# The high part of each later batch's input is rounded on the scalar engine from the staged input tile, replacing the casting DMA; semaphores and slots rearranged to suit

A Trainium2 kernel in raw Bass, reviewed for correctness before it was run.

## The reference

~~~python
import numpy as np
import jax
import jax.numpy as jnp
def _softmax(x, axis=-1):
    return jax.nn.softmax(x, axis=axis)
def _gelu(x):
    return jax.nn.gelu(x, approximate=True)
def _silu(x):
    return jax.nn.silu(x)
def _sigmoid(x):
    return jax.nn.sigmoid(x)
def _layernorm(x, axis=-1, eps=1e-05):
    m = jnp.mean(x, axis=axis, keepdims=True)
    v = jnp.var(x, axis=axis, keepdims=True)
    return (x - m) / jnp.sqrt(v + eps)
def _scatter_add(tgt, idx, src, axis=0):
    return tgt.at[idx].add(src)
def _segment_sum(src, seg, n):
    return jax.ops.segment_sum(src, seg, n)
kernel_name = 'mk_adaln_ffn_d2_seqx_r4_f29fa9'
def setup_inputs(seed: int=0):
    np.random.seed(seed)
    _w = jnp.asarray
    def _rec_inputs():
        import jax
        import jax.numpy as jnp
        _rk = jax.random.key(seed)
        x = -7.109e-05 + 0.9999 * jax.random.normal(jax.random.fold_in(_rk, 1), (8, 256, 1024), jnp.float32)
        _lenS = 256 - jax.random.randint(jax.random.fold_in(_rk, 7), (8,), 0, max(1, 256 // 4) + 1, jnp.int32)
        _lenS2 = 256 - jax.random.randint(jax.random.fold_in(_rk, 8), (8,), 0, max(1, 256 // 4) + 1, jnp.int32)
        condB_thresholds = jax.random.uniform(jax.random.fold_in(_rk, 11), (8,), jnp.float32, 0.0, 1.82799)
        condB_deltas = jax.random.uniform(jax.random.fold_in(_rk, 12), (8,), jnp.float32, 0.0, 0.0232459)
        condB_zeropoints = jax.random.uniform(jax.random.fold_in(_rk, 13), (8,), jnp.float32, 0.0, 243)
        itok_B_0_2 = jax.random.randint(jax.random.fold_in(_rk, 14), (8,), 0, 3, jnp.int32)
        return (x, condB_thresholds, condB_deltas, condB_zeropoints, itok_B_0_2)
    x, condB_thresholds, condB_deltas, condB_zeropoints, itok_B_0_2 = _rec_inputs()
    def _L0_cond_setup():
        import jax, jax.numpy as jnp
        import numpy as np
        N_LEVELS = 64
        key = jax.random.key(seed)
        k1, k2, k3, k4 = jax.random.split(key, 4)
        x = jax.random.normal(k1, (4, 1024, 1024), dtype=jnp.float32)
        G = 4
        thresholds = jnp.sort(jax.random.uniform(k2, (G,), minval=0.2, maxval=3.0))[::-1].astype(jnp.float32)
        deltas = (jax.random.uniform(k3, (G,)) * 0.02 + 0.005).astype(jnp.float32)
        zero_points = jnp.round(jax.random.uniform(k4, (G,)) * (N_LEVELS - 1)).astype(jnp.float32)
        return {'x': x, 'thresholds': thresholds, 'deltas': deltas, 'zero_points': zero_points}
    _L0_cond_all = _L0_cond_setup()
    _L0_cond_in = {k: v for k, v in _L0_cond_all.items() if k in ()}
    del _L0_cond_all
    def _L0_ffn_setup():
        import jax, jax.numpy as jnp
        import numpy as np
        LORA_SCALE = 16.0 / jnp.sqrt(16.0)
        TOP_K = 2
        key = jax.random.key(seed)
        k1, k2, k3, k4 = jax.random.split(key, 4)
        B_, S, D, O, E, R = (4, 512, 1024, 1024, 4, 16)
        x = jax.random.normal(k1, (B_, S, D), dtype=jnp.float32)
        router_w = jax.random.normal(k2, (E, D), dtype=jnp.float32) * 0.02
        A = jax.random.normal(k3, (E, R, D), dtype=jnp.float32) * 0.02
        B = jax.random.normal(k4, (O,), dtype=jnp.float32)
        B = jax.random.normal(k4, (E, O, R), dtype=jnp.float32) * 0.02
        return {'x': x, 'router_w': router_w, 'A': A, 'B': B}
    _L0_ffn_all = _L0_ffn_setup()
    _L0_ffn_in = {k: v for k, v in _L0_ffn_all.items() if k in ('router_w', 'A', 'B')}
    del _L0_ffn_all
    def _L1_cond_setup():
        import jax, jax.numpy as jnp
        import numpy as np
        B, S, D_IN, D_OUT = (4, 512, 1024, 1024)
        R, NUM_LABELERS = (32, 5)
        LORA_SCALING = 16 / 32
        key = jax.random.key(seed)
        k1, k2, k3, k4, k5 = jax.random.split(key, 5)
        x = jax.random.normal(k1, (B, S, D_IN), dtype=jnp.float32)
        labeler_index = jax.random.randint(k2, (B,), 0, NUM_LABELERS, dtype=jnp.int64)
        W = jax.random.normal(k3, (D_OUT, D_IN), dtype=jnp.float32) * 0.02
        lora_A = jax.random.normal(k4, (NUM_LABELERS, D_IN, R), dtype=jnp.float32) * 0.02
        lora_B_w = jax.random.normal(k5, (D_OUT, R), dtype=jnp.float32) * 0.02
        return {'x': x, 'labeler_index': labeler_index, 'W': W, 'lora_A': lora_A, 'lora_B_w': lora_B_w}
    _L1_cond_all = _L1_cond_setup()
    _L1_cond_in = {k: v for k, v in _L1_cond_all.items() if k in ('W', 'lora_A', 'lora_B_w')}
    del _L1_cond_all
    def _L1_ffn_setup():
        import jax, jax.numpy as jnp
        import numpy as np
        B, T, D_IN, D_OUT = (8, 512, 1024, 1024)
        N_LORAS, RANK = (16, 32)
        SCALING = 1.0
        key = jax.random.key(seed)
        ks = jax.random.split(key, 8)
        std = 1.0 / D_IN ** 0.5
        x = jax.random.normal(ks[0], (B, T, D_IN), dtype=jnp.float32)
        idx = jax.random.randint(ks[1], (B,), 0, N_LORAS)
        gate = jax.nn.one_hot(idx, N_LORAS, dtype=jnp.float32)
        kernel = jax.random.normal(ks[2], (D_IN, D_OUT), dtype=jnp.float32) * std
        bias = jnp.zeros((D_OUT,), dtype=jnp.float32)
        lora_A = jax.random.normal(ks[3], (N_LORAS, RANK, D_IN), dtype=jnp.float32) * std
        lora_B = jax.random.normal(ks[4], (N_LORAS, D_OUT, RANK), dtype=jnp.float32) * 0.01
        lora_A_shared = jax.random.normal(ks[5], (RANK, D_IN), dtype=jnp.float32) * std
        lora_B_shared = jax.random.normal(ks[6], (D_OUT, RANK), dtype=jnp.float32) * 0.01
        return {'x': x, 'gate': gate, 'kernel': kernel, 'bias': bias, 'lora_A': lora_A, 'lora_B': lora_B, 'lora_A_shared': lora_A_shared, 'lora_B_shared': lora_B_shared}
    _L1_ffn_all = _L1_ffn_setup()
    _L1_ffn_in = {k: v for k, v in _L1_ffn_all.items() if k in ('gate', 'kernel', 'bias', 'lora_A', 'lora_B', 'lora_A_shared', 'lora_B_shared')}
    del _L1_ffn_all
    return {'x': x, 'condB_thresholds': condB_thresholds, 'condB_deltas': condB_deltas, 'condB_zeropoints': condB_zeropoints, 'itok_B_0_2': itok_B_0_2, 'L0_ffn_router_w': _L0_ffn_in['router_w'], 'L0_ffn_A': _L0_ffn_in['A'], 'L0_ffn_B': _L0_ffn_in['B'], 'L1_cond_W': _L1_cond_in['W'], 'L1_cond_lora_A': _L1_cond_in['lora_A'], 'L1_cond_lora_B_w': _L1_cond_in['lora_B_w'], 'L1_ffn_gate': _L1_ffn_in['gate'], 'L1_ffn_kernel': _L1_ffn_in['kernel'], 'L1_ffn_bias': _L1_ffn_in['bias'], 'L1_ffn_lora_A': _L1_ffn_in['lora_A'], 'L1_ffn_lora_B': _L1_ffn_in['lora_B'], 'L1_ffn_lora_A_shared': _L1_ffn_in['lora_A_shared'], 'L1_ffn_lora_B_shared': _L1_ffn_in['lora_B_shared']}
def reference(x, condB_thresholds, condB_deltas, condB_zeropoints, itok_B_0_2, L0_ffn_router_w, L0_ffn_A, L0_ffn_B, L1_cond_W, L1_cond_lora_A, L1_cond_lora_B_w, L1_ffn_gate, L1_ffn_kernel, L1_ffn_bias, L1_ffn_lora_A, L1_ffn_lora_B, L1_ffn_lora_A_shared, L1_ffn_lora_B_shared):
    import jax
    import jax.numpy as jnp
    def _L0_cond_ref(x, thresholds, deltas, zero_points):
        import jax, jax.numpy as jnp
        import numpy as np
        N_LEVELS = 64
        G = thresholds.shape[0]
        gi = jnp.sum(jnp.abs(x)[..., None] <= thresholds, axis=-1)
        idx = jnp.minimum(gi, G - 1)
        d = deltas[idx]
        zp = zero_points[idx]
        x_quant = jnp.clip(jnp.round(x / d) + zp, 0, N_LEVELS - 1)
        x_dequant = (x_quant - zp) * d
        return jnp.where(gi == G, jnp.float32(0), x_dequant)
    def _L0_ffn_ref(x, router_w, A, B):
        import jax, jax.numpy as jnp
        import numpy as np
        LORA_SCALE = 16.0 / jnp.sqrt(16.0)
        TOP_K = 2
        D = x.shape[-1]
        flat = x.reshape(-1, D)
        logits = flat @ router_w.T
        topk_vals, topk_idx = jax.lax.top_k(logits, TOP_K)
        sparse = jnp.full_like(logits, -jnp.inf)
        rows = jnp.arange(logits.shape[0])[:, None]
        sparse = sparse.at[rows, topk_idx].set(topk_vals)
        gates = jax.nn.softmax(sparse, axis=-1)
        mid = jnp.einsum('tf,erf->ter', flat, A)
        all_deltas = jnp.einsum('ter,eor->teo', mid, B) * LORA_SCALE
        delta = jnp.einsum('te,teo->to', gates, all_deltas)
        return delta.reshape(*x.shape[:-1], -1)
    def _L1_cond_ref(x, labeler_index, W, lora_A, lora_B_w):
        import jax, jax.numpy as jnp
        import numpy as np
        B, S, D_IN, D_OUT = (4, 512, 1024, 1024)
        R, NUM_LABELERS = (32, 5)
        LORA_SCALING = 16 / 32
        base = jnp.einsum('bsi,oi->bso', x, W)
        labelers_A = lora_A[labeler_index]
        low = jnp.einsum('bsi,bir->bsr', x, labelers_A)
        delta = jnp.einsum('bsr,or->bso', low, lora_B_w) * LORA_SCALING
        return base + delta
    def _L1_ffn_ref(x, gate, kernel, bias, lora_A, lora_B, lora_A_shared, lora_B_shared):
        import jax, jax.numpy as jnp
        import numpy as np
        B, T, D_IN, D_OUT = (8, 512, 1024, 1024)
        N_LORAS, RANK = (16, 32)
        SCALING = 1.0
        base_out = jnp.matmul(x, kernel) + bias
        b = gate.shape[0]
        x_flat = x.reshape(b, -1, x.shape[-1])
        A_eff = jnp.einsum('bn,nri->bri', gate, lora_A)
        B_eff = jnp.einsum('bn,nor->bor', gate, lora_B)
        Ax = jnp.einsum('bri,bti->btr', A_eff, x_flat)
        delta_flat = jnp.einsum('bor,btr->bto', B_eff, Ax)
        Ax_s = jnp.einsum('ri,bti->btr', lora_A_shared, x_flat)
        delta_flat = delta_flat + jnp.einsum('or,btr->bto', lora_B_shared, Ax_s)
        delta = delta_flat.reshape(x.shape[:-1] + (kernel.shape[-1],))
        return base_out + (SCALING * delta).astype(base_out.dtype)
    x = x + _L0_ffn_ref(_L0_cond_ref(x, condB_thresholds, condB_deltas, condB_zeropoints), L0_ffn_router_w, L0_ffn_A, L0_ffn_B)
    x = x + _L1_ffn_ref(_L1_cond_ref(x, itok_B_0_2, L1_cond_W, L1_cond_lora_A, L1_cond_lora_B_w), L1_ffn_gate, L1_ffn_kernel, L1_ffn_bias, L1_ffn_lora_A, L1_ffn_lora_B, L1_ffn_lora_A_shared, L1_ffn_lora_B_shared)
    return x
_drawn_inputs = setup_inputs
def setup_inputs(seed=0):
    import zlib
    import numpy as np
    out = dict(_drawn_inputs(seed))
    spreads = {'L1_ffn_bias': (0.0, 0.1)}
    factors = {'L1_cond_lora_A': 2.748,
     'L1_cond_lora_B_w': 2.745,
     'L1_ffn_lora_A': 2.753,
     'L1_ffn_lora_B': 2.755,
     'L1_ffn_lora_A_shared': 2.772,
     'L1_ffn_lora_B_shared': 2.782}
    for name, (base, spread) in spreads.items():
        noise = np.random.default_rng([zlib.crc32(name.encode()), seed]).standard_normal(out[name].shape)
        drawn = base * np.exp(spread * noise) if base else spread * noise
        out[name] = jnp.asarray(drawn.astype(out[name].dtype))
    for name, factor in factors.items():
        out[name] = (out[name] * factor).astype(out[name].dtype)
    return out
~~~

## The kernel before

This version passed the check below.

Parts that the change does not touch are left out, as marked.

~~~python
import numpy as np
import concourse.bass as bass
from concourse import mybir
F32 = mybir.dt.float32
F32R = mybir.dt.float32r
I16 = mybir.dt.int16
I32 = mybir.dt.int32
U8 = mybir.dt.uint8
ALU = mybir.AluOpType
ACT = mybir.ActivationFunctionType
AX = mybir.AxisListType.X
P = 128
BATCH = 8
TOK = 256
TT = TOK // P
D = 1024
KT = D // P
G = 8
E, R0 = 4, 16
ER = E * R0
RT = ER + E
R = 32
NL = 16
RG = P // NL
NG = R // RG
LAB = 5
HALF = D // 2
HALVES = 2
STEPS = HALVES * KT
BG = P // R
LEVELS = 63.0
TOP_K = 2.0
ZSLOTS = 4
KPARTS = 4
WARM, WARMUPS = 256, 7
LORA0 = 4.0
LORA1 = 0.5
def build(nc, a, out_t, itok):
# ... lines 39 to 55 left out
    xq, _ = place("xq", [P, 2, KT, TOK], F32)
    xs, xs_at = place("xs", [P, KT, TOK], F32)
    ost, ost_at = place("ost", [P, TT, D], F32)
    x_hi, x_hi_at = place("x_hi", [P, 2, KT, TOK], F32R)
    x_lo, x_lo_at = place("x_lo", [P, 2, KT, TOK], F32R)
    ub, ub_at = place("ub", [P, 2, KT, 2 * R], F32)
# ... lines 62 to 115 left out
    t_dram = nc.dram_tensor("t_dram", (R, BATCH, D), F32).ap()
    u_dram = nc.dram_tensor("u_dram", (BATCH, P, KT, R), F32).ap()
    bank = [nc.alloc_psum_tensor(f"bank{i}", [P, HALF], F32)[:] for i in range(8)]
    obank, sbank, cols = bank[0:4], bank[4:6], bank[0:6]
    zbank, midbank = bank[6], bank[7]
    vbank, cbank = [midbank, zbank], midbank
    kfirst = [obank[1], obank[2], obank[3], sbank[1], zbank, obank[0]]
    tbank = [midbank, zbank]
    ubank = [(obank[3] if i == 1 else sbank[0])[:, 0:BATCH * R] for i in range(KT)]
    kbank = [[kfirst[o % len(kfirst)] for o in range(KT)], [zbank if o == KT - 2 else sbank[1] for o in range(KT)]]
    mgbank = midbank[:, HALF // 2:HALF]
    sem = nc.alloc_semaphore
    bdmask_in, ident_in, before_in, ab_in, bw_in, itok_in, alt_in, ra_in = (
        sem(n) for n in ("bdmask_in", "ident_in", "before_in", "ab_in", "bw_in", "itok_in", "alt_in", "ra_in"))
    lb_in = [sem(f"lb_in{g}") for g in range(NG)]
    xq_in = [sem("xq_in0"), sem("xq_in1")]
    k2_in, w_in, bet_in = sem("k2_in"), [sem("w_in0"), sem("w_in1")], sem("bet_in")
    bias_in, x_done = sem("bias_in"), sem("x_done")
    ones_made, bias_hi_made, bias_made, taken = sem("ones_made"), sem("bias_hi_made"), sem("bias_made"), sem("taken")
    lora_in = [sem(f"lora_in{g}") for g in range(NG)]
    small_in, warm_made = sem("small_in"), sem("warm_made")
    k_part_in = [sem(f"k_part_in{i}") for i in range(KPARTS)]
    ab_hi_made, ab_lo_made = sem("ab_hi_made"), sem("ab_lo_made")
    xs_in, z_read = sem("xs_in"), sem("z_read")
    u_stored = [sem("u_stored0"), sem("u_stored1")]
    ub_in = [sem("ub_in0"), sem("ub_in1")]
    tb_in = [sem("tb_in0"), sem("tb_in1")]
    t_stored = [sem(f"t_stored{g}") for g in range(NG)]
    x_first_in = sem("x_first_in")
    out_stored = [sem("out_stored0"), sem("out_stored1")]
    ident_made = sem("ident_made")
    tables, table_step, gmix_made = sem("tables"), sem("table_step"), sem("gmix_made")
    afull, afree, afree_late, tfull = sem("afull"), sem("afree"), sem("afree_late"), sem("tfull")
    cfull, cbd_made = sem("cfull"), sem("cbd_made")
    kp_read = sem("kp_read")
    vfull, v_lo_made, v_made, v_copied = sem("vfull"), sem("v_lo_made"), sem("v_made"), sem("v_copied")
    bwp_padded, bwp_hi_made, bwp_made = sem("bwp_padded"), sem("bwp_hi_made"), sem("bwp_made")
    t_made = sem("t_made")
    kfull, k_sum, kp_hi_made, kp_lo_made = sem("kfull"), sem("k_sum"), sem("kp_hi_made"), sem("kp_lo_made")
    w_hi_made, w_lo_made = sem("w_hi_made"), sem("w_lo_made")
    ufull, u_made = sem("ufull"), sem("u_made")
    ofull, p_hi_made, ofree = sem("ofull"), sem("p_hi_made"), sem("ofree")
    abs_made, levels_made, raised = sem("abs_made"), sem("levels_made"), sem("raised")
    valued, begun, masked, merged = sem("valued"), sem("begun"), sem("masked"), sem("merged")
    mid_made, gate_step, gap_made, exp_made = sem("mid_made"), sem("gate_step"), sem("gap_made"), sem("exp_made")
    gates_made = sem("gates_made")
    mg_made, mgt_full, mgt_made = sem("mg_made"), sem("mgt_full"), sem("mgt_made")
    x_hi_made, x_lo_made, x_hi_in, x_neg_made, x_lo_in = (
        sem(n) for n in ("x_hi_made", "x_lo_made", "x_hi_in", "x_neg_made", "x_lo_in"))
    bet_hi_made, bet_lo_made, bpfull, bp_made = sem("bet_hi_made"), sem("bet_lo_made"), sem("bpfull"), sem("bp_made")
    bp_lo_made, bp_copied = sem("bp_lo_made"), sem("bp_copied")
    mg_zeroed = sem("mg_zeroed")
    bufull, bu_made = sem("bufull"), sem("bu_made")
    zfull, zt_made = sem("zfull"), sem("zt_made")
    XPARTS = 2
    XK = KT // XPARTS
    RING = len(obank)
    CRING = len(cols)
    TILES = TT * HALVES
    AHEAD = 2
    LAGS = [(2, 4, 5, 6, 7, 9), (2, 3, 3, 4, 4, 5), (3, 4, 4, 5, 6, 8), (3, 6, 6, 7, 8, 10), (2, 5, 5, 6, 8, 9), (2, 3, 3, 3, 4, 5), (1, 2, 2, 4, 4, 5), (2, 2, 3, 3, 4, 6)]
    TAKEN = [0, 1, 0, 2, 2, 2, 1, 1, 1, 1, 1, 1, 1, 1, 1, 1, 1, 2]
    ORDER = [(c, g) for c in range(BATCH) for g in range(G)]
    SLOTS = STEPS + BATCH * KT
    LAST = STEPS + BATCH * KT - 8
    rest, room = len(ORDER) - AHEAD - sum(TAKEN), LAST + 1 - len(TAKEN)
    TAKEN += [(i + 1) * rest // room - i * rest // room for i in range(room)]
    TAKEN += [0] * (SLOTS - len(TAKEN))
    starts = [AHEAD + sum(TAKEN[:i]) for i in range(SLOTS + 1)]
    GROUPS = [ORDER[starts[i]:starts[i + 1]] for i in range(SLOTS)] + [[]]
    DONE = [max([-1] + [i for i in range(SLOTS) if (c, G - 1) in GROUPS[i]]) for c in range(BATCH)]
    MID, RANK, EXP, GATE, TURN, OUT = {}, {}, {}, {}, {}, {}
    for c, d in enumerate(DONE):
        mid_at, rank_at, exp_at, gate_at, turn_at, out_at = LAGS[c]
        MID[d + mid_at], RANK[d + rank_at], EXP[d + exp_at], GATE[d + gate_at], TURN[d + turn_at] = c, c, c, c, c
        OUT[d + out_at if c < ZSLOTS else max(d + out_at, STEPS + (c - ZSLOTS + 1) * KT)] = c
    OUT = {c: at for at, c in OUT.items()}
    OUT_AT = OUT
    OUT = {at: c for c, at in OUT_AT.items()}
    XAT, ZAT = (2, 4), 4
    V_AT = (4, 10)
    AB_PARTS = [(0, slice(0, D)), (1, slice(0, HALF)), (1, slice(HALF, D))]
    LOADS = STEPS - 2
    TLAG = 3
    def step_of(m):
        return m if m < KT else m + 2
    def load_of(n):
        return n if n < KT else 2 * KT - 1 - n if n < KT + 2 else n - 2
    def tile_of(n):
        return n if n < KT else STEPS - 1 - n
    def side(n):
        return n % 2 if n < KT else (n + 1) % 2
    def former(m):
        return {KT: KT - 1, KT + 1: KT - 2}.get(m, m - 2)
    ZEND = [max(b * KT - 1, OUT_AT[b] - STEPS, 1) for b in range(BATCH)]
    CLOSE = [max(b * KT + 1, ZEND[b] + 1) for b in range(BATCH)]
    LAG = 3
    TAKE = [max(2 * q + 1, CLOSE[q // TILES]) + LAG for q in range(BATCH * TILES)]
    def slot(b, j):
        return STEPS + b * KT + j
    HOMES = [[0, 1, 2, 3]]
    for c in range(1, BATCH):
        first, second, third, fourth = HOMES[-1]
        HOMES.append([third, fourth, second, first])
    def acc(c):
        return HOMES[c][0]
    def turn(c, g):
        return HOMES[c][0 if g == 0 else 1 + (g - 1) % 3]
    def group(g):
        return slice(G - 1 - g, G - g)
    x_v, w_v, k_v = a["xt"], a["w"], a["k"]
    KO = KT // KPARTS
    with nc.allow_non_contiguous_dma(reason="rows of 1 KB and small constants"), nc.Block() as block:
        @block.gpsimd
        def _(pool):
            def quant_input(c):
                if c == 1:
                    pool.wait_ge(w_in[0], 16 * 2)
                if c >= 2:
                    pool.wait_ge(levels_made, (c - 1) * G)
                    pool.wait_ge(abs_made, c - 1)
                pool.dma_start(xq[:, c % 2], x_v[c]).then_inc(xq_in[c % 2], 16)
            def x_split(c):
                if c == 1:
                    pool.wait_ge(ofull, STEPS)
                else:
                    pool.wait_ge(x_done, c - 1)
                pool.dma_start(x_hi[:, c % 2], x_v[c]).then_inc(x_hi_in, 16)
                for p in range(XPARTS):
                    part = slice(p * XK, (p + 1) * XK)
                    pool.wait_ge(x_neg_made, (c - 1) * XPARTS + p + 1)
                    pool.dma_start(x_lo[:, c % 2, part], x_v[c][:, part], accum_op=ALU.add).then_inc(x_lo_in, 16)
            for c in range(1, 4):
                quant_input(c)
            for c in range(1, BATCH):
                x_split(c)
                if c + 3 < BATCH:
                    quant_input(c + 3)
        @block.sync
        def _(sp):
            sp.dma_start(small, a["small"]).then_inc(small_in, 16)
            sp.dma_start(itok_sb, itok).then_inc(itok_in, 16)
            for g in range(NG):
                sp.dma_start(la[:, g], a["la"][:, g]).then_inc(lora_in[g], 16)
            sp.dma_start(bw, a["bw"]).then_inc(bw_in, 16)
            sp.dma_start(ab_raw, a["ab"]).then_inc(ab_in, 16)
            sp.dma_start(wst[0], w_v[0]).then_inc(w_in[0], 16)
            for i in range(KPARTS):
                sp.dma_start(kst[:, i * KO:(i + 1) * KO], k_v[0, :, i * KO:(i + 1) * KO]).then_inc(k_part_in[i], 16)
            sp.dma_start(ident_raw, a["ident"]).then_inc(ident_in, 16)
            sp.dma_start(bdmask, a["bdmask"]).then_inc(bdmask_in, 16)
            sp.dma_start(xq[:, 0], x_v[0]).then_inc(x_first_in, 16)
            sp.dma_start(wst[1], w_v[1]).then_inc(w_in[1], 16)
            sp.wait_ge(itok_in, 16)
            label = [sp.value_load(itok_sb[0:1, b:b + 1], min_val=0, max_val=LAB - 1) for b in range(BATCH)]
            for b in range(BATCH):
                sp.dma_start(alt[b % BG * R:(b % BG + 1) * R, b // BG],
                             a["alt"][bass.ds(label[b], 1)].rearrange("o r i -> (o r) i")).then_inc(alt_in, 16)
            for g in range(NG):
                sp.dma_start(lb[:, g], a["lb"][:, g]).then_inc(lb_in[g], 16)
            sp.dma_start(before, a["before"]).then_inc(before_in, 16)
            sp.dma_start(ra, a["ra"]).then_inc(ra_in, 16)
            def table_rows(g):
                sp.wait_ge(t_made, HALVES * (g + 1))
                at = g // 2 * 2 * R
                sp.dma_start(t_dram[g * RG:(g + 1) * RG].rearrange("r b d -> (r b) d"), tst[at:at + 2 * R, g % 2]).then_inc(t_stored[g], 16)
            def adapters(b):
                s = b % 2
                sp.dma_start(ub[:, s, :, 0:R], u_dram[b]).then_inc(ub_in[s], 16)
                sp.dma_start(ub[:, s, :, R:2 * R], a["al"][bass.ds(label[b], 1)].rearrange("o p k r -> p (o k) r")).then_inc(ub_in[s], 16)
            def rows(b):
                sp.dma_start(tb[0:R, b % 2], t_dram[:, b]).then_inc(tb_in[b % 2], 16)
            def u_store(i):
                sp.wait_ge(u_made, i + 1)
                sp.dma_start(u_dram[:, :, i].rearrange("b p r -> p b r"), ust[:, i % 2].rearrange("p (b r) -> p b r", b=BATCH)).then_inc(u_stored[i % 2], 16)
            for m in range(2, LOADS):
                n = step_of(m)
                sp.wait_ge(w_hi_made, former(m) + 1)
                sp.wait_ge(w_lo_made, former(m) + 1)
                sp.wait_ge(ufull, min(former(m) + 1, KT))
                sp.dma_start(wst[side(n)], w_v[tile_of(n)]).then_inc(w_in[side(n)], 16)
                if m == 2:
                    sp.wait_ge(kp_hi_made, KT)
                    sp.wait_ge(kp_lo_made, KT)
                    sp.dma_start(kst, k_v[1]).then_inc(k2_in, 16)
                if m - 2 < KT:
                    u_store(m - 2)
                if 0 <= m - TLAG < NG:
                    table_rows(m - TLAG)
                if m == KT + 2:
                    for g in range(NG):
                        sp.wait_ge(t_stored[g], 16)
                    sp.wait_ge(kfull, HALVES * KT)
                    for s in range(2):
                        rows(s)
                    sp.dma_start(bias_raw, a["bias"]).then_inc(bias_in, 16)
            for s in range(2):
                sp.wait_ge(u_stored[s], 16 * KT // 2)
            sp.wait_ge(w_hi_made, LOADS - 1)
            sp.wait_ge(w_lo_made, LOADS - 1)
            sp.dma_start(bet, a["bet"]).then_inc(bet_in, 16)
            sp.wait_ge(w_hi_made, LOADS)
            sp.wait_ge(w_lo_made, LOADS)
            for b in range(2):
                adapters(b)
            sp.wait_ge(ofull, STEPS)
            sp.dma_start(xs, x_v[0]).then_inc(xs_in, 16)
            def xs_load(b):
                sp.wait_ge(x_lo_made, XPARTS)
                sp.wait_ge(z_read, b)
                sp.dma_start(xs, x_v[b]).then_inc(xs_in, 16)
                if b + 1 < BATCH:
                    adapters(b + 1)
            xs_load(1)
            for b in range(BATCH):
                if b + 2 < BATCH:
                    xs_load(b + 2)
                for t in range(TT):
                    if b + 1 < BATCH:
                        sp.wait_ge(taken, b * TILES + (t + 1) * HALVES)
                        sp.dma_start(out_t[b, t], ost[:, t]).then_inc(out_stored[t], 16)
                    else:
                        for h in range(HALVES):
                            at = slice(h * HALF, (h + 1) * HALF)
                            sp.wait_ge(taken, b * TILES + t * HALVES + h + 1)
                            sp.dma_start(out_t[b, t, :, at], ost[:, t, at]).then_inc(out_stored[t], 16)
                if b + 2 < BATCH:
                    sp.wait_ge(ofull, STEPS + (b + 1) * TILES)
                    rows(b + 2)
            for t in range(TT):
                sp.wait_ge(out_stored[t], 16 * (BATCH - 1 + HALVES))
        @block.scalar
        def _(act):
            def magnitude(c):
                if c:
                    act.wait_ge(masked, c * (G - 1))
                nc.scalar.activation(absx, xq[:, c % 2], ACT.Abs).then_inc(abs_made, 1)
            def levels(c, g):
                if g == 0 and c == 0:
                    act.wait_ge(x_first_in, 16)
                elif g == 0:
                    act.wait_ge(xq_in[c % 2], 16 * ((c + 1) // 2))
                if c * G + g >= 2:
                    act.wait_ge(raised, c * G + g - 1)
                nc.scalar.activation(level[:, g % 2], xq[:, c % 2], ACT.Copy, scale=inv[:, group(g)]).then_inc(levels_made, 1)
            def raise_levels(c, g):
                act.wait_ge(levels_made, c * G + g + 1)
                if g == 3 and c == 0:
                    act.wait_ge(ab_lo_made, len(AB_PARTS))
                if g == 3 and c:
                    act.wait_ge(mid_made, c)
                elif g >= 4:
# ... lines 368 to 379 left out
                    magnitude(c)
            def weight_hi(m):
                n = step_of(m)
                act.wait_ge(w_in[side(n)], 16 * (m // 2 + 1))
                if n >= 2:
                    act.wait_ge(ofull, n - 1)
                nc.scalar.activation(w_hi[side(n)], wst[side(n)], ACT.Copy).then_inc(w_hi_made, 1)
            def kp_split(h):
                for o in range(KT):
                    act.wait_ge(k_sum, h * KT + o + 1)
                    if h == 1 and o < KT - 1:
                        act.wait_ge(kp_read, o + 1)
                    elif h == 1:
                        act.wait_ge(ofull, KT)
                    if h == 1:
                        act.wait_ge(vfull, 1)
                    nc.scalar.activation(kp_hi[:, o], kst[:, o], ACT.Copy).then_inc(kp_hi_made, 1)
            def v_lo_rows(h):
                act.wait_ge(vfull, h + 1)
                for g in range(2):
                    act.wait_ge(t_stored[g], 16)
                nc.scalar.activation(tb[R:2 * R, 0, h * HALF:(h + 1) * HALF], vbank[h][0:R], ACT.Copy, scale=LORA1).then_inc(v_lo_made, 1)
            def v_copy():
                act.wait_ge(v_made, HALVES)
                nc.scalar.activation(tb[R:2 * R, 1], tb[R:2 * R, 0], ACT.Copy).then_inc(v_copied, 1)
            def bwp_hi():
                act.wait_ge(bw_in, 16)
                nc.scalar.activation(bwp_k[:, :, R:2 * R], bw[:, :, 0:R], ACT.Copy).then_inc(bwp_hi_made, 1)
            def gate_exp(c):
                act.wait_ge(gap_made, c + 1)
                nc.scalar.activation(expo, gap, ACT.Exp).then_inc(exp_made, 1)
            def gated_out(c):
                act.wait_ge(mgt_full, c + 1)
                if c >= ZSLOTS:
                    act.wait_ge(ofull, STEPS + (c - ZSLOTS + 1) * TILES)
                nc.scalar.activation(zt[2 * R:P, c % ZSLOTS], mgbank[ER:2 * ER, 0:TOK], ACT.Copy).then_inc(mgt_made, 1)
            def x_part(p):
                act.wait_ge(xs_in, 16)
                act.wait_ge(ofull, STEPS)
                part = slice(p * XK, (p + 1) * XK)
                nc.scalar.activation(x_hi[:, 0, part], xs[:, part], ACT.Copy).then_inc(x_hi_made, 1)
            def x_neg(c, p):
                act.wait_ge(x_hi_in, 16 * c)
                part = slice(p * XK, (p + 1) * XK)
                nc.scalar.activation(x_lo[:, c % 2, part], x_hi[:, c % 2, part].bitcast(F32), ACT.Copy, scale=-1.0).then_inc(x_neg_made, 1)
            def bu_out(c):
                act.wait_ge(bufull, c + 1)
                if c >= 2:
                    act.wait_ge(zfull, c - 1)
                nc.scalar.activation(bu[2 * R:P, c % 2], zbank[ER:2 * ER, TOK:TOK + 2 * R], ACT.Copy).then_inc(bu_made, 1)
            def bp_lo_out():
                for h in range(HALVES):
                    act.wait_ge(bpfull, h + 1)
                    for g in range(2, NG):
                        act.wait_ge(t_stored[g], 16)
                    nc.scalar.activation(tb[2 * R:P, 0, h * HALF:(h + 1) * HALF], sbank[h][0:ER], ACT.Copy).then_inc(bp_lo_made, 1)
            def bp_copy():
                act.wait_ge(bp_made, HALVES)
                nc.scalar.activation(tb[2 * R:P, 1], tb[2 * R:P, 0], ACT.Copy).then_inc(bp_copied, 1)
            def bias_hi():
                act.wait_ge(bias_in, 16)
                nc.scalar.activation(bias, bias_raw, ACT.Copy).then_inc(bias_hi_made, 1)
            def out_tile(n):
                c, (t, h) = n // TILES, divmod(n % TILES, HALVES)
                act.wait_ge(ofull, STEPS + n + 1)
                if c:
                    act.wait_ge(out_stored[t], 16 * c)
                nc.scalar.activation(ost[:, t, h * HALF:(h + 1) * HALF], cols[n % CRING], ACT.Copy).then_inc(taken, 1)
            def rows_out(n):
                g, h = divmod(n, HALVES)
                act.wait_ge(tfull, n + 1)
                at = g // 2 * 2 * R
                nc.scalar.activation(tst[at:at + 2 * R, g % 2, h * HALF:(h + 1) * HALF], tbank[g % 2][h * 2 * R:(h + 1) * 2 * R],
                                     ACT.Copy).then_inc(t_made, 1)
            for m in range(KT // 4):
                act.wait_ge(afull, m + 1)
                for i in range(2):
                    last = nc.scalar.activation(
                        aefft[:, 2 * m + i].rearrange("p (b g r) -> p b g r", b=BATCH, g=NG),
                        obank[m][:, i * BATCH * R:(i + 1) * BATCH * R].rearrange("p (g r b) -> p b g r", g=NG, b=BATCH), ACT.Copy)
                last.then_inc(afree, 1)
            act.wait_ge(ab_in, 16)
            for part in AB_PARTS:
                nc.scalar.activation(ab[(slice(None),) + part], ab_raw[(slice(None),) + part], ACT.Copy).then_inc(ab_hi_made, 1)
            weight_hi(0)
            kp_split(0)
            bwp_hi()
            act.wait_ge(ident_in, 16)
            nc.scalar.activation(ident, ident_raw, ACT.Copy).then_inc(ident_made, 1)
            def u_out(n):
                act.wait_ge(ufull, n + 1)
                if n >= 2:
                    act.wait_ge(u_stored[n % 2], 16 * (n // 2))
                nc.scalar.activation(ust[:, n % 2], ubank[n], ACT.Copy).then_inc(u_made, 1)
            act.wait_ge(tables, 1)
            def p_out(n):
                act.wait_ge(ofull, n + 1)
                h, i = n // KT, tile_of(n)
                nc.scalar.activation(p_hi[:, h, i], obank[n % RING], ACT.Copy).then_inc(p_hi_made, 1)
            levels(0, 0)
            raise_levels(0, 0)
# ... lines 481 to 491 left out
            levels(0, 2)
            for n in range(STEPS):
                if n > 1 and n + 1 < STEPS and n + 1 not in (KT, KT + 1):
                    weight_hi(load_of(n + 1))
                if n == KT:
# ... lines 497 to 506 left out
                if n - 3 == V_AT[1]:
                    v_copy()
                if n == STEPS - 1:
                    act.wait_ge(ofull, STEPS - 1)
                    act.wait_ge(bet_in, 16)
                    nc.scalar.activation(betp, bet, ACT.Copy).then_inc(bet_hi_made, 1)
                if n in OUT:
                    gated_out(OUT[n])
                if n == STEPS - 2:
                    bias_hi()
                if n == 0:
# ... lines 518 to 523 left out
                if n in EXP:
                    gate_exp(EXP[n])
            p_out(STEPS - 1)
            for p in range(XPARTS):
                x_part(p)
            for c, g in GROUPS[STEPS + 1]:
                quant(c, g)
            bp_lo_out()
            bu_out(0)
            for q in range(BATCH * KT + LAG + 1):
                b, j = divmod(q, KT)
                if q - 1 in ZEND:
                    z = ZEND.index(q - 1)
                    act.wait_ge(zfull, z + 1)
                    if z >= ZSLOTS:
                        act.wait_ge(ofull, STEPS + (z - ZSLOTS + 1) * TILES)
                    nc.scalar.activation(zt[0:2 * R, z % ZSLOTS], zbank[0:2 * R, 0:TOK], ACT.Copy).then_inc(zt_made, 1)
                if q == 2:
                    bp_copy()
# ... lines 543 to 550 left out
                if slot(b, j) in EXP:
                    gate_exp(EXP[slot(b, j)])
                if b + 1 < BATCH and j in XAT:
                    x_neg(b + 1, XAT.index(j))
                if b + 1 < BATCH and j == ZAT:
                    bu_out(b + 1)
            for n in range(BATCH * TILES):
# ... lines 558 to 560 left out
        def _(dve):
# ... lines 562 to 572 left out
            def merge(c, g):
                dve.wait_ge(valued, c * G + g + 1)
                dve.wait_ge(masked, c * (G - 1) + g)
                if g == 1:
                    dve.wait_ge(begun, c + 1)
                else:
                    dve.wait_ge(merged, c * (G - 1) + g - 1)
                nc.vector.copy_predicated(val[:, acc(c)], inside[:, g % 2], val[:, turn(c, g)]).then_inc(merged, 1)
# ... lines 581 to 593 left out
            def weight_lo(m):
                n = step_of(m)
                dve.wait_ge(w_hi_made, m + 1)
                if n >= 2:
                    dve.wait_ge(ofull, n - 1)
                nc.vector.tensor_tensor(w_lo[side(n)], wst[side(n)], w_hi[side(n)].bitcast(F32), ALU.subtract).then_inc(w_lo_made, 1)
            def v_add(h):
# ... lines 601 to 607 left out
            def k_add(h, o):
                if h:
                    dve.wait_ge(k2_in, 16)
                else:
                    dve.wait_ge(k_part_in[o // KO], 16)
                dve.wait_ge(kfull, h * KT + o + 1)
# ... lines 614 to 633 left out
            GATE_STEPS = 10
# ... lines 635 to 671 left out
            def x_part(p):
                dve.wait_ge(x_hi_made, p + 1)
                part = slice(p * XK, (p + 1) * XK)
                nc.vector.tensor_tensor(x_lo[:, 0, part], xs[:, part], x_hi[:, 0, part].bitcast(F32),
                                        ALU.subtract).then_inc(x_lo_made, 1)
            for m in range(KT // 4, KT // 2):
                dve.wait_ge(afull, m + 1)
# ... lines 679 to 683 left out
            def ab_lo(n):
                dve.wait_ge(ab_hi_made, n + 1)
                at = (slice(2 * R, 3 * R) if n else slice(R, 2 * R),) + AB_PARTS[n]
                nc.vector.tensor_tensor(ab[at], ab_raw[at], ab[at].bitcast(F32), ALU.subtract).then_inc(ab_lo_made, 1)
            ab_lo(0)
# ... lines 689 to 711 left out
            def p_out(n):
# ... lines 713 to 716 left out
                nc.vector.tensor_tensor(p_lo[:, h, i], obank[n % RING], p_hi[:, h, i].bitcast(F32), ALU.subtract).then_inc(ofree, 1)
            for n in range(STEPS):
                if 1 < n < KT:
                    k_add(1, n - 2)
                if n == KT:
                    k_add(1, KT - 1)
                    kp_lo_part(1)
                if n and n + 1 < STEPS and n + 1 not in (KT, KT + 1):
                    weight_lo(load_of(n + 1))
                if n:
                    p_out(n - 1)
                if n - 1 in V_AT:
                    v_add(V_AT.index(n - 1))
                if n == STEPS - 1:
                    dve.wait_ge(bet_hi_made, 1)
                    nc.vector.tensor_tensor(betp[:, :, 0:ER], bet[:, :, 0:ER], betp[:, :, ER:2 * ER].bitcast(F32), ALU.subtract).then_inc(bet_lo_made, 1)
# ... lines 733 to 736 left out
                ranks(n)
            p_out(STEPS - 1)
            for p in range(XPARTS):
                x_part(p)
            dve.wait_ge(bias_hi_made, 1)
# ... lines 742 to 752 left out
        def _(pe):
# ... lines 754 to 792 left out
            for o in range(KT):
                if o < KT // 2:
                    pe.wait_ge(afree, o // 2 + 1)
                else:
                    pe.wait_ge(afree_late, o // 2 - KT // 4 + 1)
                last = mm(cbank[:, 0:BATCH * R], bw[:, o], aefft[:, o], start=o == 0, stop=o == KT - 1)
# ... lines 799 to 816 left out
            def table_product(n):
# ... lines 818 to 821 left out
                elif g == 1:
                    pe.wait_ge(k_sum, KT)
                else:
                    pe.wait_ge(t_made, HALVES * (g - 1))
                mm(tbank[g % 2][h * 2 * R:(h + 1) * 2 * R], gm, lb[:, g, h * HALF:(h + 1) * HALF], start=True, stop=True).then_inc(tfull, 1)
            def mid(c):
                pe.wait_ge(merged, (c + 1) * (G - 1))
                pe.wait_ge(ra_in, 16)
                if c:
                    pe.wait_ge(mgt_made, c)
                else:
                    pe.wait_ge(v_made, 1)
                for t in range(TT):
# ... lines 835 to 845 left out
            def z_begin(c):
# ... lines 847 to 849 left out
                if c:
                    pe.wait_ge(zt_made, c)
                    pe.wait_ge(bu_made, c)
                else:
                    pe.wait_ge(v_made, HALVES)
                for k in range(KT):
                    last = mm(zbank[ER:2 * ER, TOK:TOK + 2 * R], bet[:, k, ER:2 * ER], ub[:, t, k], start=k == 0, stop=k == KT - 1)
                last.then_inc(bufull, 1)
                pe.wait_ge(xs_in, 16 * (c + 1))
                for k in range(KT):
                    last = mm(zbank[0:2 * R, 0:TOK], ub[:, t, k], xs[:, k], start=k == 0, stop=False)
                last.then_inc(z_read, 1)
            def z_end(c):
                pe.wait_ge(bu_made, c + 1)
                pe.wait_ge(mgt_made, c + 1)
                mm(zbank[0:2 * R, 0:TOK], bu[2 * R:P, c % 2], zt[2 * R:P, c % ZSLOTS], start=False, stop=True).then_inc(zfull, 1)
            for n in range(STEPS):
                h, i = n // KT, tile_of(n)
                if n < KT - 1:
                    u_product(n)
                    if n:
                        u_adapters(n)
                    else:
                        for k in range(len(kfirst), KT):
                            k_update(0, k)
# ... lines 875 to 881 left out
                for o in range(KT):
# ... lines 883 to 890 left out
                    if n == KT - 1 and o < KT - 1:
                        last.then_inc(kp_read, 1)
                    if n == KT - 1 and o == KT - 2:
                        k_update(1, n)
                last.then_inc(ofull, 1)
                if n == 0:
                    u_adapters(0)
                if n < NG:
                    for i in range(HALVES):
                        table_product(n * HALVES + i)
                if n == KT - 1:
                    u_product(n)
                    u_adapters(n)
                if 0 < n < KT - 1:
                    k_update(1, n - 1)
                if n in V_AT:
                    v_product(V_AT.index(n))
                if n in MID and h:
                    mid(MID[n])
                if n in TURN:
                    gated_turn(TURN[n])
            pe.wait_ge(bet_lo_made, 1)
            pe.wait_ge(k_sum, HALVES * KT)
            for h in range(HALVES):
                for o in range(KT):
                    k = tile_of(h * KT + o)
                    pe.wait_ge(ofree, h * KT + o + 1)
                    mm(sbank[h], betp[:, k], p_hi[:, h, k], start=o == 0, stop=False)
                    last = mm(sbank[h], betp[:, k], p_lo[:, h, k], start=False, stop=o == KT - 1)
                last.then_inc(bpfull, 1)
            z_begin(0)
            def close(n):
                c, (t, h) = n // TILES, divmod(n % TILES, HALVES)
                mm(cols[n % CRING], zt[:, c % ZSLOTS, t * P:(t + 1) * P], tb[:, c % 2, h * HALF:(h + 1) * HALF],
                   start=False, stop=True).then_inc(ofull, 1)
            for q in range(BATCH * KT):
                b, j = divmod(q, KT)
                n, part = divmod(q, 2)
                s, (t, h) = b % 2, divmod(n % TILES, HALVES)
                if q == 0:
                    pe.wait_ge(x_lo_made, XPARTS)
                elif j == 0:
                    pe.wait_ge(x_hi_in, 16 * b)
                    pe.wait_ge(x_lo_in, 16 * b * XPARTS)
                if part == 0:
                    if n < RING:
                        pe.wait_ge(ofree, STEPS)
                    elif n < CRING:
                        pe.wait_ge(bp_made, HALVES)
                    else:
                        pe.wait_ge(taken, n - CRING + 1)
                o, at = cols[n % CRING], slice(t * P, (t + 1) * P)
                if part == 0:
                    if n == 0:
                        pe.wait_ge(ones_made, 1)
                        pe.wait_ge(bias_made, 1)
                    mm(o, ones, bias[:, h * HALF:(h + 1) * HALF], start=True, stop=False)
                for k in range(part * KT // 2, (part + 1) * KT // 2):
                    mm(o, x_hi[:, s, k, at], p_hi[:, h, k], start=False, stop=False)
                    mm(o, x_hi[:, s, k, at], p_lo[:, h, k], start=False, stop=False)
                    last = mm(o, x_lo[:, s, k, at], p_hi[:, h, k], start=False, stop=False)
                if j == KT - 1:
                    last.then_inc(x_done, 1)
                if q in ZEND:
                    z_end(ZEND.index(q))
                if q in CLOSE:
                    c = CLOSE.index(q)
                    pe.wait_ge(zt_made, c + 1)
                    pe.wait_ge(tb_in[c % 2], 16 * (c // 2 + 1))
                    pe.wait_ge(v_made, HALVES)
                    pe.wait_ge(v_copied, 1)
                    pe.wait_ge(bp_made, HALVES)
                    if c:
                        pe.wait_ge(bp_copied, 1)
                    for m in range(c * TILES, min((c + 1) * TILES, (q + 1) // 2)):
                        close(m)
                elif part and q > CLOSE[b]:
                    close(n)
                if slot(b, j) in MID:
                    mid(MID[slot(b, j)])
                if slot(b, j) in TURN:
                    gated_turn(TURN[slot(b, j)])
                if b + 1 < BATCH and j == ZAT:
                    z_begin(b + 1)
def kernel(**inputs):
# ... lines 976 to 981 left out
    arrays = {
        "xt": c(v["x"].reshape(BATCH, TOK, KT, P).transpose(0, 3, 2, 1)),
        "small": c(np.concatenate([
            np.broadcast_to(np.concatenate([v["condB_thresholds"], v["condB_deltas"], v["condB_zeropoints"]]), (P, 3 * G)),
            np.tile(v["L1_ffn_gate"].T, (RG, 1)), (i16[:, None] // NL == np.arange(RG)[None, :]).astype(np.float32)], axis=1)),
        "ra": c(np.concatenate([v["L0_ffn_A"].reshape(ER, D), v["L0_ffn_router_w"]]).reshape(RT, KT, P).transpose(2, 1, 0)),
        "bet": c(np.tile(v["L0_ffn_B"].reshape(E, KT, P, R0).transpose(2, 1, 0, 3).reshape(P, KT, ER), (1, 1, 2))),
        "w": c(v["L1_cond_W"].reshape(KT, P, KT, P).transpose(2, 1, 0, 3)),
        "k": c(v["L1_ffn_kernel"].reshape(KT, P, HALVES, HALF).transpose(2, 1, 0, 3)),
        "ab": c(np.tile(np.stack([v["L1_ffn_lora_A_shared"], v["L1_ffn_lora_B_shared"].T], 1), (3, 1, 1))),
        "la": c(v["L1_ffn_lora_A"].transpose(1, 0, 2).reshape(NG, P, D).transpose(1, 0, 2)),
        "lb": c(v["L1_ffn_lora_B"].transpose(2, 0, 1).reshape(NG, P, D).transpose(1, 0, 2)),
        "bw": c(np.tile(v["L1_cond_lora_B_w"].reshape(KT, P, R).transpose(1, 0, 2), (1, 1, BG))),
# ... lines 995 to 1003 left out
    aps = {k: nc.dram_tensor(f"{k}_in", x.shape, mybir.dt.from_np(x.dtype), kind="ExternalInput").ap() for k, x in arrays.items()}
    out_t = nc.dram_tensor("out_t", (BATCH, TT, P, D), F32, kind="ExternalOutput").ap()
# ... lines 1006 to 1010 left out
~~~

## The change

For batches 1 to 7, the float32r high part `x_hi` used to come from a casting DMA on the GpSimd queue that read the same 1 MiB of input a second time. The tile `xs` is already in SBUF for the adapter product, so the scalar engine now rounds `xs` into `x_hi` and then writes the negated copy into `x_lo`, to which the accumulating DMA still adds x. `x_hi_made` replaces `x_hi_in`, guards the reload of `xs`, and the two halves move to slots 1 and 3 of a batch. This removes seven DMAs of 1 MiB and a round trip through the GpSimd queue.

~~~diff
--- before.py
+++ after.py
@@ -159,10 +159,10 @@
     valued, begun, masked, merged = sem("valued"), sem("begun"), sem("masked"), sem("merged")
     mid_made, gate_step, gap_made, exp_made = sem("mid_made"), sem("gate_step"), sem("gap_made"), sem("exp_made")
     gates_made = sem("gates_made")
     mg_made, mgt_full, mgt_made = sem("mg_made"), sem("mgt_full"), sem("mgt_made")
-    x_hi_made, x_lo_made, x_hi_in, x_neg_made, x_lo_in = (
-        sem(n) for n in ("x_hi_made", "x_lo_made", "x_hi_in", "x_neg_made", "x_lo_in"))
+    x_hi_made, x_lo_made, x_neg_made, x_lo_in = (
+        sem(n) for n in ("x_hi_made", "x_lo_made", "x_neg_made", "x_lo_in"))
     bet_hi_made, bet_lo_made, bpfull, bp_made = sem("bet_hi_made"), sem("bet_lo_made"), sem("bpfull"), sem("bp_made")
     bp_lo_made, bp_copied = sem("bp_lo_made"), sem("bp_copied")
     mg_zeroed = sem("mg_zeroed")
     bufull, bu_made = sem("bufull"), sem("bu_made")
@@ -191,9 +191,9 @@
         OUT[d + out_at if c < ZSLOTS else max(d + out_at, STEPS + (c - ZSLOTS + 1) * KT)] = c
     OUT = {c: at for at, c in OUT.items()}
     OUT_AT = OUT
     OUT = {at: c for c, at in OUT_AT.items()}
-    XAT, ZAT = (2, 4), 4
+    XAT, ZAT = (1, 3), 4
     V_AT = (4, 10)
     AB_PARTS = [(0, slice(0, D)), (1, slice(0, HALF)), (1, slice(HALF, D))]
     LOADS = STEPS - 2
     TLAG = 3
@@ -235,13 +235,8 @@
                     pool.wait_ge(levels_made, (c - 1) * G)
                     pool.wait_ge(abs_made, c - 1)
                 pool.dma_start(xq[:, c % 2], x_v[c]).then_inc(xq_in[c % 2], 16)
             def x_split(c):
-                if c == 1:
-                    pool.wait_ge(ofull, STEPS)
-                else:
-                    pool.wait_ge(x_done, c - 1)
-                pool.dma_start(x_hi[:, c % 2], x_v[c]).then_inc(x_hi_in, 16)
                 for p in range(XPARTS):
                     part = slice(p * XK, (p + 1) * XK)
                     pool.wait_ge(x_neg_made, (c - 1) * XPARTS + p + 1)
                     pool.dma_start(x_lo[:, c % 2, part], x_v[c][:, part], accum_op=ALU.add).then_inc(x_lo_in, 16)
@@ -321,8 +316,9 @@
             sp.wait_ge(ofull, STEPS)
             sp.dma_start(xs, x_v[0]).then_inc(xs_in, 16)
             def xs_load(b):
                 sp.wait_ge(x_lo_made, XPARTS)
+                sp.wait_ge(x_hi_made, b * XPARTS)
                 sp.wait_ge(z_read, b)
                 sp.dma_start(xs, x_v[b]).then_inc(xs_in, 16)
                 if b + 1 < BATCH:
                     adapters(b + 1)
@@ -418,10 +414,16 @@
                 act.wait_ge(ofull, STEPS)
                 part = slice(p * XK, (p + 1) * XK)
                 nc.scalar.activation(x_hi[:, 0, part], xs[:, part], ACT.Copy).then_inc(x_hi_made, 1)
             def x_neg(c, p):
-                act.wait_ge(x_hi_in, 16 * c)
+                act.wait_ge(xs_in, 16 * (c + 1))
+                if c == 1:
+                    act.wait_ge(ofull, STEPS)
+                else:
+                    act.wait_ge(x_done, c - 1)
                 part = slice(p * XK, (p + 1) * XK)
+                nc.scalar.activation(x_hi[:, c % 2, part], xs[:, part], ACT.Copy).then_inc(x_hi_made, 1)
+                act.wait_ge(x_hi_made, c * XPARTS + p + 1)
                 nc.scalar.activation(x_lo[:, c % 2, part], x_hi[:, c % 2, part].bitcast(F32), ACT.Copy, scale=-1.0).then_inc(x_neg_made, 1)
             def bu_out(c):
                 act.wait_ge(bufull, c + 1)
                 if c >= 2:
@@ -929,9 +931,8 @@
                 s, (t, h) = b % 2, divmod(n % TILES, HALVES)
                 if q == 0:
                     pe.wait_ge(x_lo_made, XPARTS)
                 elif j == 0:
-                    pe.wait_ge(x_hi_in, 16 * b)
                     pe.wait_ge(x_lo_in, 16 * b * XPARTS)
                 if part == 0:
                     if n < RING:
                         pe.wait_ge(ofree, STEPS)
~~~

## The check

The check is the build for the chip, then a run in the instruction-level simulator with its race detector on. The run must end, and the outputs must be finite and agree with the reference within bounds. The ways it can end:

A. it passes
B. a data race: two accesses to the same memory (SBUF, PSUM or DRAM) that nothing orders, a PSUM bank conflict among them
C. a semaphore race: a wait that different increments can meet, or an increment or clear that is not ordered with a wait and can change what the wait sees
D. deadlock or hang: instructions wait on each other for ever, whether the build finds the cycle, the simulator stops, or the run times out
E. NaN or inf turns up in an output or on the way
F. wrong values: finite, but they differ from the reference by more than the check allows
G. a read of memory that was never written or still holds another tile's data, or an access out of bounds
H. the build refuses the kernel: no space, an operand or instruction that the hardware rules do not allow, or a check of the builder such as low-precision accumulation
I. the chip stops the program with an error

## The review, before the run

**`xs`, one buffer, now with one more reader.** SP writes it. PE reads it in `z_begin`, DVE in `x_part`, and ACT in `x_part` and now in `x_neg`.
- Reload b waits `x_lo_made` 2, `z_read` b and the new `sp.wait_ge(x_hi_made, b * XPARTS)`.
- `x_hi_made` counts 2 from `x_part` and 2 per `x_neg` batch. The value 2b therefore means that both halves of batch b-1 have been read.
- The read side waits `xs_in` 16(c+1), which is load number c+1. Load c+1 cannot start before both readers of load c have finished, so no wait on `xs_in` is ambiguous.

**`x_hi` write after read.** Slot c%2 was last read by batch c-2.
- `act.wait_ge(x_done, c - 1)` covers PE.
- For c=2, DVE's read of slot 0 is covered because PE waited `x_lo_made` 2 at q=0, before `x_done` 1.
- For c=1, `ofull` STEPS is the condition that the DMA used.

**`x_hi` read after write.**
- On ACT itself, `act.wait_ge(x_hi_made, c * XPARTS + p + 1)` gives 2+2(c-1)+p+1, the right number.
- PE lost its direct wait. The chain is `x_hi_made`, negation, `x_neg_made`, the GpSimd DMA, then `x_lo_in` 32b, and it covers both halves. The kernel already relies on such chains: `p_hi` reaches PE through `ofree` only.

**`x_lo`.** Same writers and counts as before. The GpSimd queue's dropped waits on `ofull` and `x_done` now arrive through `x_neg_made`. DMAs of neighbouring batches share `x_lo_in` exactly as before. The DMA of batch b+1 still needs `x_done` b and stays behind batch b's on the same queue.

**Deadlock, the main suspicion.** ACT now blocks on `xs_in` and `x_done` at q=8(c-1)+1, one slot earlier. With G=8 the schedule gives `DONE` = 5, 12, 20, 31, 41, 52, 62, 72 and `ZEND` = 1, 7, 15, 25, 34, 41, 51, 62.
- `x_neg(c,0)` falls at ACT q = 1, 9, 17, 25, 33, 41, 49.
- From c=2 it needs `z_begin(c-1)` at PE q = 4, 12, 20, 28, 36, 44. Those need `zt_made` from ACT q = 2, 8, 16, 26, 35, 42, each earlier than the blocked slot.
- `x_done` c-1 comes at PE q = 8(c-1)-1. PE up to there needs only ACT slots no later than its own q.
- SP is in order. `xs_load(c)` follows the stores of batch c-3, whose last `out_tile` is at ACT q = 10, 18, 26, 34, 42 for c = 3 to 7. All precede `x_neg(c,0)`.
- `xs_load(c)` also needs `x_neg(c-1,1)` at ACT q = 8(c-2)+3, which is earlier.
- For c=1, `xs_load(1)` needs only `z_begin(0)` and the `x_part` steps, all ahead of the q loop. PE's wait for `zt_made` 1 at q=2 may stall but ends.
- ACT no longer waits on the GpSimd queue in `x_neg`. An `x_split` held behind `quant_input(7)` therefore cannot hold back ACT there directly.

**Overlaid addresses.** Several buffers are placed over earlier ones. `x_hi` slot 1 is written later than before, after the same `ofull` STEPS. `x_lo` slot 1 is written at ACT q=1 instead of q=2, so it no longer follows the `bp_made` wait in `bp_copy`. That matters only if an address there is still read by the bp steps, whose visible operands (`sbank`, `tb`) stay live afterwards. This deserves the least trust because the placement lines are not shown.

**Numerics and build.** The rounding is the `ACT.Copy` into float32r that batch 0 already uses, and `x_lo` is taken from the rounded value. Shapes agree at [128, 4, 256]. No shown use of `x_hi_in` remains. No PSUM use or size changes.

Chances: A 0.89, B 0.04, C 0.02, D 0.03, E 0.003, F 0.01, G 0.003, H 0.003, I 0.001.

Forecast: A

## The result

The version failed with a semaphore race.

~~~text
SemaphoreRace: Pool (I-132) increments semaphore 199:x_lo_in from 32 to 48 and is not ordered after PE (I-3157)'s wait for it >= 32, which can be met by Pool (I-125) (incremented it to 16), Pool (I-127) (incremented it to 32) and also by Pool (I-127) (incremented it to 32) and this update: on hardware the wait may pass after either.
~~~

## The repair

A later version passed the same check. Against the failing version:

~~~diff
--- before.py
+++ after.py
@@ -154,20 +154,21 @@
     kfull, k_sum, kp_hi_made, kp_lo_made = sem("kfull"), sem("k_sum"), sem("kp_hi_made"), sem("kp_lo_made")
     w_hi_made, w_lo_made = sem("w_hi_made"), sem("w_lo_made")
     ufull, u_made = sem("ufull"), sem("u_made")
     ofull, p_hi_made, ofree = sem("ofull"), sem("p_hi_made"), sem("ofree")
     abs_made, levels_made, raised = sem("abs_made"), sem("levels_made"), sem("raised")
     valued, begun, masked, merged = sem("valued"), sem("begun"), sem("masked"), sem("merged")
     mid_made, gate_step, gap_made, exp_made = sem("mid_made"), sem("gate_step"), sem("gap_made"), sem("exp_made")
     gates_made = sem("gates_made")
     mg_made, mgt_full, mgt_made = sem("mg_made"), sem("mgt_full"), sem("mgt_made")
-    x_hi_made, x_lo_made, x_neg_made, x_lo_in = (
-        sem(n) for n in ("x_hi_made", "x_lo_made", "x_neg_made", "x_lo_in"))
+    x_hi_made, x_lo_made, x_neg_made = (
+        sem(n) for n in ("x_hi_made", "x_lo_made", "x_neg_made"))
+    x_lo_in = [sem("x_lo_in0"), sem("x_lo_in1")]
     bet_hi_made, bet_lo_made, bpfull, bp_made = sem("bet_hi_made"), sem("bet_lo_made"), sem("bpfull"), sem("bp_made")
     bp_lo_made, bp_copied = sem("bp_lo_made"), sem("bp_copied")
     mg_zeroed = sem("mg_zeroed")
     bufull, bu_made = sem("bufull"), sem("bu_made")
     zfull, zt_made = sem("zfull"), sem("zt_made")
     XPARTS = 2
     XK = KT // XPARTS
     RING = len(obank)
     CRING = len(cols)
@@ -233,19 +234,19 @@
                     pool.wait_ge(w_in[0], 16 * 2)
                 if c >= 2:
                     pool.wait_ge(levels_made, (c - 1) * G)
                     pool.wait_ge(abs_made, c - 1)
                 pool.dma_start(xq[:, c % 2], x_v[c]).then_inc(xq_in[c % 2], 16)
             def x_split(c):
                 for p in range(XPARTS):
                     part = slice(p * XK, (p + 1) * XK)
                     pool.wait_ge(x_neg_made, (c - 1) * XPARTS + p + 1)
-                    pool.dma_start(x_lo[:, c % 2, part], x_v[c][:, part], accum_op=ALU.add).then_inc(x_lo_in, 16)
+                    pool.dma_start(x_lo[:, c % 2, part], x_v[c][:, part], accum_op=ALU.add).then_inc(x_lo_in[c % 2], 16)
             for c in range(1, 4):
                 quant_input(c)
             for c in range(1, BATCH):
                 x_split(c)
                 if c + 3 < BATCH:
                     quant_input(c + 3)
         @block.sync
         def _(sp):
             sp.dma_start(small, a["small"]).then_inc(small_in, 16)
@@ -926,19 +927,19 @@
                 mm(cols[n % CRING], zt[:, c % ZSLOTS, t * P:(t + 1) * P], tb[:, c % 2, h * HALF:(h + 1) * HALF],
                    start=False, stop=True).then_inc(ofull, 1)
             for q in range(BATCH * KT):
                 b, j = divmod(q, KT)
                 n, part = divmod(q, 2)
                 s, (t, h) = b % 2, divmod(n % TILES, HALVES)
                 if q == 0:
                     pe.wait_ge(x_lo_made, XPARTS)
                 elif j == 0:
-                    pe.wait_ge(x_lo_in, 16 * b * XPARTS)
+                    pe.wait_ge(x_lo_in[b % 2], 16 * XPARTS * ((b + 1) // 2))
                 if part == 0:
                     if n < RING:
                         pe.wait_ge(ofree, STEPS)
                     elif n < CRING:
                         pe.wait_ge(bp_made, HALVES)
                     else:
                         pe.wait_ge(taken, n - CRING + 1)
                 o, at = cols[n % CRING], slice(t * P, (t + 1) * P)
                 if part == 0:
~~~

## Why

**The lines.** Batches 1 to 7 share one counter for the accumulating DMA: `pool.dma_start(x_lo[:, c % 2, part], x_v[c][:, part], accum_op=ALU.add).then_inc(x_lo_in, 16)`. PE waits for it with `pe.wait_ge(x_lo_in, 16 * b * XPARTS)` at the start of each batch b from 1 on.

**The arithmetic.**
- `XPARTS` is 2, so the wait for 32 is the one at b=1, which is q=8.
- The first two DMAs are c=1, p=0 and p=1, taking the counter to 16 and 32. These are I-125 and I-127.
- The third, from 32 to 48, is c=2, p=0. This is I-132.
- The numbers fit the Pool code. A wait precedes I-127. Then come `quant_input(4)`, with two waits and a DMA, one more wait, and I-132.

**What holds I-132 back.** Its Pool wait is `x_neg_made` >= 3, and ACT makes that in `x_neg(2, 0)` after `act.wait_ge(x_done, c - 1)`, here 1. PE gives `x_done` 1 at q=7, at the end of batch 0. PE's wait for 32 comes after that, at q=8. I-132 may therefore be in flight while PE waits.

No visible wait tells Pool or ACT that I-125 has finished. The counter can then reach 32 from I-127 and I-132 while I-125 is incomplete, which is the message. The Trainium skill's page "DMA: Bandwidth & Descriptors" says that the 16 engines finish independently, and that two DMAs in flight on one semaphore can fill each other's count.

By the printed lines the same pattern stands at b=2: the wait for 64 at q=16 is exposed to batch 3's DMA, whose `x_neg` waits `x_done` 2 from q=15. It need not stand at every later batch, since other ACT waits ahead of `x_neg`, such as `act.wait_ge(mgt_full, c + 1)` in `gated_out`, can order some of them. The message names only b=1.

**Why the version before may have passed.** There, c=2 began with a third kind of DMA on the Pool queue, the one that filled `x_hi`. ACT ran `act.wait_ge(x_hi_in, 16 * c)` before the negation that releases the `x_lo` DMA. The `x_hi` DMA of c=2 was issued after batch 1's two `x_lo` DMAs. By the same page, a GpSimd DMA posts from all 16 engines, and each post is strongly ordered behind that engine's earlier writes. Its full count therefore implied that batch 1's two DMAs had landed. The change removed both the DMA and the wait.

That the checker reasons this way is an inference. The other candidate is the move of `XAT` from (2, 4) to (1, 3). No printed line of ACT between those two points waits for PE beyond q=8, but some lines there are left out. Neither edit was run alone.

**The repair.** `x_lo_in` becomes a pair, indexed by `c % 2` on Pool. PE waits `pe.wait_ge(x_lo_in[b % 2], 16 * XPARTS * ((b + 1) // 2))`.
- The targets are 32, 64, 96, 128 for b=1, 3, 5, 7 and 32, 64, 96 for b=2, 4, 6. These equal the sums of the increments.
- The next increment of the same counter comes from batch b+2. Its `x_neg` waits `x_done` b+1, which PE gives at the end of batch b, after the wait at that batch's start.
- Every later increment is thus ordered after the wait, and only the batch's own two DMAs can complete the count.

This is a cure: it removes the case in which PE could start on an unfinished half. The declarations, the increment and the wait belong together. The repair keeps `XAT = (1, 3)`, the rounding on ACT and the absence of `x_hi_in`, so none of these has to be undone.

## On a chip

It could do harm on a chip: PE could pass with part of I-125 or I-127 not landed and multiply partitions of `x_lo` that still hold the negated `x_hi`, giving wrong sums with no error. This rests on the skill page on DMA, which reports stale partitions on trn2 when two DMAs in flight shared one semaphore. How often this kernel would hit it is not run.

## The review in hindsight

The review stood at the right place and closed it too early: "DMAs of neighbouring batches share `x_lo_in` exactly as before. The DMA of batch b+1 still needs `x_done` b and stays behind batch b's on the same queue."

Three things there were not checked. `x_done` b is given at the end of batch b-1, just before PE's wait for batch b, so it does not order the later increment after that wait. A place behind on the same queue does not mean that the earlier DMA has completed on all its engines. "Exactly as before" overlooked that ACT used to wait for a full `x_hi_in` count from a DMA issued between the two batches, and the diff deletes that wait.

Writing the two PE events side by side, `x_done` 1 at q=7 and the wait for 32 at q=8, and then asking which line proves the first `x_lo` DMA complete before the third is issued, would have shown the gap.

The review did apply the right test to `xs_in`, where it showed that load c+1 cannot start before the readers of load c have finished. The same test on `x_lo_in` fails. Much of its effort went to deadlock and to the overlaid addresses.

## What to carry to other kernels

When a change removes a DMA or the wait on it, look for other DMAs of the same queue whose completion that wait may have implied. For each counting semaphore fed by DMAs, check that the next increment cannot be issued until the earlier wait has passed or every earlier increment is known to have landed. Place the event that releases the next DMA and the wait in program order on the waiting engine: a release just before the wait does not protect it. Where buffers alternate, consider one semaphore per slot, and check that each slot's next DMA is issued only after the consumer's wait for the previous one has passed.
